# A change to a kernel

A Trainium2 kernel in raw Bass. Each change is traced through the code before it is run; then its result is given, and at the end why.

## The inputs

From the reference program:

~~~python
kernel_name = 'mk_macaron_d1_jaxref_r8_1e8380'
~~~

The reference program's inputs, by name, type and shape:

~~~text
L0_attn_x: float32 [32, 256, 128]
L0_attn_in_w1: float32 [512, 128]
L0_attn_conv_w1: float32 [256, 1, 4]
L0_attn_conv_b1: float32 [256]
L0_attn_xp_w1: float32 [40, 256]
L0_attn_dtp_w1: float32 [256, 8]
L0_attn_dtp_b1: float32 [256]
L0_attn_A_log1: float32 [256, 16]
L0_attn_Dvec1: float32 [256]
L0_attn_out_w1: float32 [128, 256]
L0_attn_in_w2: float32 [512, 128]
L0_attn_conv_w2: float32 [256, 1, 4]
L0_attn_conv_b2: float32 [256]
L0_attn_xp_w2: float32 [40, 256]
L0_attn_dtp_w2: float32 [256, 8]
L0_attn_dtp_b2: float32 [256]
L0_attn_A_log2: float32 [256, 16]
L0_attn_Dvec2: float32 [256]
L0_attn_out_w2: float32 [128, 256]
L0_ffn_gate_w: float32 [8, 128]
L0_ffn_wg: float32 [8, 512, 128]
L0_ffn_wu: float32 [8, 512, 128]
L0_ffn_wd: float32 [8, 128, 512]
~~~

## The kernel

This version passes the check below. Parts that the changes do not touch are left out, as marked.

~~~python
from contextlib import ExitStack
import concourse.bass as bass
from concourse import mybir
F32 = mybir.dt.float32
F32R = mybir.dt.float32r
I32 = mybir.dt.int32
U32 = mybir.dt.uint32
ALU = mybir.AluOpType
ACT = mybir.ActivationFunctionType
AX_X = mybir.AxisListType.X
P = 128
DMA = 16
EPS = 1e-5
# ... lines 14 to 29 left out
SP_AT = {"rows": 8}
EARLY, MIDDLE, Y_BUFS = 9, 12, 3
NSTATE = 16
POOL_UNITS = (3, 9, 15)
TURNED_UNITS = (2, 4, 6, 8, 10, 12, 14)
# ... lines 35 to 41 stand in the diff
def on_pool(n):
    return n % NSTATE in POOL_UNITS
def on_turn(n):
    return n % NSTATE in TURNED_UNITS
# ... lines 46 to 51 left out
    whole, part = divmod(n, NSTATE)
    mine = [m for m in range(NSTATE) if m not in POOL_UNITS and m not in TURNED_UNITS]
    return (u + whole) * len(mine) + sum(m < part for m in mine)
def decays_before(u, n):
# ... lines 56 to 61 stand in the diff
    eng.wait_ge(sem, value)
def macaron_kernel(nc, x, gateT, wgT, wuT, wdT, inT, xpT, dtpT, chan, outT, ident, tri, e_rank,
                   e_reset, tile_rank, dest, pad, out):
    T, D = x.shape
    L = 256
    NT = T // P
    NP = T // (2 * L)
    E = gateT.shape[1]
    I = wgT.shape[1] // E
    IC = I // P
    DI = inT.shape[2] // 2
    C = DI // P
    NS = 16
    RK = dtpT.shape[1]
    KW = 4
# ... lines 77 to 79 left out
    S = 2
    W = S * L
    G = 4
    NG = NT // G
    HT = 2
    TP = HT * P
    TILES = -(-(2 * T + E * (TP - 1)) // TP)
    TILES = -(-TILES // 4) * 4
# ... lines 88 to 90 left out
    rows = nc.dram_tensor("state_rows", [2, 2 * NS, W], F32, kind="Internal").ap()
    yt = nc.dram_tensor("token_outputs", [2 * T + 4 * TP, D], F32, kind="Internal").ap()
    with ExitStack() as ctx:
        def sb(name, shape, dt=F32):
# ... lines 95 to 97 left out
        X = sb("X", [P, NT, D])
# ... lines 99 to 110 left out
        tri_sb = sb("tri_sb", [P, P])
        ones_sb = sb("ones_sb", [P, P])
        half = sb("half", [P, NT])
        dest_sb = sb("dest_sb", [P, NT, 2])
        pad_sb = sb("pad_sb", [P, 1])
        slot_out = sb("slot_out", [P, TILES * HT], U32)
        slot_token = sb("slot_token", [P, TILES * HT], I32)
# ... lines 118 to 124 left out
        ve = sb("ve", [P, NT])
        rs = sb("rs", [P, NT])
        mean = sb("mean", [P, NT])
        best = sb("best", [P, 2, NT])
        wt = sb("wt", [P, 2, NT])
        rank_sb = sb("rank_sb", [P, E])
        er_sb = sb("er_sb", [P, E * NT])
        tn_sb = sb("tn_sb", [1, TILES])
        I1 = sb("I1", [P, 2, NT])
        cnt = sb("cnt", [P, 4, E])
        cnti = sb("cnti", [P, 2, E], I32)
        SLf = sb("SLf", [P, 2, NT])
        tef = sb("tef", [1, TILES])
        te = sb("te", [1, TILES], I32)
        R = 4
        CW = C * W
        BUF = R * (3 * CW + W) + 3 * CW
        buf = sb("buf", [P, BUF])
# ... lines 143 to 147 left out
        def carve(at, n):
            return buf[:, at:at + n]
# ... lines 150 to 154 left out
        wd_e = carve(1040, 4 * IC * D).rearrange("p (b w) -> p b w", w=IC * D)
        sg = carve(3088, 2 * 2 * TP).rearrange("p (b w) -> p b w", w=2 * TP)
        hid = carve(4112, 2 * IC * TP).rearrange("p (b w) -> p b w", w=IC * TP)
        yo = carve(6160, 4 * HT * D).rearrange("p (b h d) -> p b h d", h=HT, d=D)
        rowsN = carve(7184, 4 * G * D).rearrange("p (b t d) -> p b t d", t=G, d=D)
        xnTr = carve(9264, 2 * G * P).rearrange("p (b d) -> p b d", d=G * P)
        COLS, NB, POOL_B = TILES * HT, 8, 6
        EP = P // G
        gate_pad = carve(0, G * P).rearrange("p (j c) -> p j c", c=P)
        logitsT = carve(G * P, 2 * G * P).rearrange("p (b c) -> p b c", b=2)
        shift_all = carve(3 * G * P, NT)
        part_of = carve(10288, 2 * NT)
        col_of = carve(10416, 2 * NT)
        dest1 = carve(10544, 2 * NT)
        pad_out = carve(10672, COLS)
        empty = carve(10816, COLS)
        hot_part = carve(0, 2 * NB * P).rearrange("p (b j c) -> p b j c", j=NB, c=P)
        is_col = carve(2048, 2 * NB * COLS).rearrange("p (b j c) -> p b j c", j=NB, c=COLS)
        hot_col = carve(4352, 2 * NB * COLS).rearrange("p (b j c) -> p b j c", j=NB, c=COLS)
        LG = carve(11312, NT * E).rearrange("p (t e) -> p t e", e=E)
        O12 = carve(11824, 2 * E * NT).rearrange("p (k e t) -> p k e t", k=2, e=E)
        MK = carve(12848, E * NT).rearrange("p (e t) -> p e t", e=E)
# ... lines 177 to 183 stand in the diff
        y_in = carve(0, 8 * G * D).rearrange("p (b t k d) -> p b t k d", t=G, k=2, d=D)
        SLi = carve(10960, 2 * NT).bitcast(I32)
        SLp = carve(11088, 2 * NT).bitcast(I32)
        dA = over[:, 0:R * CW].rearrange("p (b c s t) -> p b c s t", b=R, c=C, s=S)
        hs = carve(0, R * CW).rearrange("p (b w) -> p b w", b=R)
        hC = carve(R * CW, R * CW).rearrange("p (b w) -> p b w", b=R)
        Cs = carve(2 * R * CW, R * W).rearrange("p (b w) -> p b w", b=R)
        rest = R * (2 * CW + W)
        prod = carve(rest, 2 * CW).rearrange("p (b w) -> p b w", b=2)
        Bs = carve(rest + 2 * CW, 2 * W).rearrange("p (b w) -> p b w", b=2)
# ... lines 194 to 200 stand in the diff
        bc_out = sb("bc_out", [BC, W])
        BT = I1[:, :, :].rearrange("p r (q n) -> p r q n", n=NS)
        assert G * NS == NT
# ... lines 204 to 209 left out
        bank = [pairs[i // 2][:, (i % 2) * 512:(i % 2 + 1) * 512] for i in range(8)]
# ... lines 211 to 214 left out
        def half_in(n, b):
            return 1 if b == (vector_before(0, n) - 1) % 2 else 0
        names = """
# ... lines 218 to 224 stand in the diff
            experts_done expA_done dtp_zeroed diag_ready taps_spread taps_ready parts_ready skip_ready gT_pe gT_done BT_pe BT_done duT_pe duT_done scaled_done turned0 turned1 gated du_done dve_pre
            act_pre pe_pre vareps_pre rstd_pre shift_pre res_done pe_post negA_done bcB_ready bc_copied bc_stored C_in0 C_in1 C_in2 C_in3 B_in0 B_in1 dA_ready
            dP_ready0 dP_ready1 mul_done pool_mul_done scan_done0 scan_done1 hC_ready y_done""".split()
# ... lines 228 to 230 left out
        def _(sp):
            for dst, src in [(id_sb[:, :], ident), (tri_sb[:, :], tri), (gate_sb[:, :], gateT),
                             (rank_sb[:, :], e_rank), (er_sb[:, :], e_reset), (tn_sb[:, :], tile_rank),
                             (dest_sb[:, :, :], dest)]:
                sp.dma_start(dst, src).then_inc(s["loaded_s"], DMA)
            for j in range(4):
                t0, t1 = j * NT // 4, (j + 1) * NT // 4
                sp.dma_start(X[:, t0:t1, :], x[t0 * P:t1 * P, :].rearrange("(t p) d -> p t d", p=P)
                             ).then_inc(s[f"loaded_x{j}"], DMA)
# ... lines 240 to 245 stand in the diff
                store_tokens(0, g)
            sp.wait_ge(s["dtp_zeroed"], 1)
            for dst, src in [(in_sb[:, :, :], inT.rearrange("r p n -> p r n")),
# ... lines 249 to 253 left out
                sp.dma_start(dst, src).then_inc(s["loaded_m"], DMA)
# ... lines 255 to 258 left out
            def outputs_there(m):
                for b in range(4):
                    sp.wait_ge(s[f"st{b}"], (m + 1) * TILES // 4 * HT * DMA)
# ... lines 262 to 264 left out
            def load_early(g):
                wait(sp, s["comb_done"], g - Y_BUFS + 1)
                sp.dma_start(y_pre[:, g % Y_BUFS, :, :, :], y_rows(g)).then_inc(s[f"y_pre{g % Y_BUFS}"], DMA)
            for g in range(MIDDLE):
                load_early(g)
            def store_rows(u, r):
                sp.wait_ge(s["bc_copied"], u + 1)
                sp.dma_start(rows[r, :, :], bc_out[:, :]).then_inc(s["bc_stored"], DMA)
            def fetch_C(u, r, n):
                if n == 0:
                    sp.wait_ge(s["bc_stored"], (u + 1) * DMA)
                    sp.sem_inc(s["fetch_turn"], 1)
                wait(sp, s["hC_ready"], u * NS + n + 1 - R)
                sp.dma_start(Cs[:, n % R, :], rows[r, NS + n:NS + n + 1, :].broadcast_to([P, W])
                             ).then_inc(s[f"C_in{n % R}"], DMA)
            def fetch_B(u, r, n):
                turn = pool_before(u, n)
                if n == POOL_UNITS[0]:
                    sp.wait_ge(s["bc_stored"], (u + 1) * DMA)
                    sp.sem_inc(s["fetch_turn"], 1)
                wait(sp, s["pool_mul_done"], turn - 1)
                sp.dma_start(Bs[:, turn % 2, :], rows[r, n:n + 1, :].broadcast_to([P, W])
                             ).then_inc(s[f"B_in{turn % 2}"], DMA)
            def pair_rows(p, last):
                for r in range(2):
                    u = p * 2 + r
                    for n in range(NS):
# ... lines 292 to 302 left out
                        if r == 1 and n == SP_AT["rows"] and MIDDLE + Y_BUFS + p < NG:
# ... lines 304 to 308 left out
            for g in range(MIDDLE, MIDDLE + Y_BUFS):
                load_early(g)
            pair_rows(0, False)
# ... lines 312 to 325 stand in the diff
                    if g >= 4:
                        sp.wait_ge(s["comb_done"], NG + g - 3)
                    sp.dma_start(y_in[:, g % 4, :, :, :], y_rows(g)).then_inc(s[f"y_in{g % 4}"], DMA)
                if g >= 3:
                    h = g - 3
                    sp.wait_ge(s["comb_done"], NG + h + 1)
                    sp.dma_start(out[h * G * P:(h + 1) * G * P, :].rearrange("(t p) d -> p t d", p=P),
                                 X[:, h * G:(h + 1) * G, :]).then_inc(s["stored"], DMA)
            sp.wait_ge(s["stored"], NG * DMA)
        @block.gpsimd
        def _(pool):
            pool.memset(ones_sb[:, :], 1.0).then_inc(s["consts"], 1)
# ... lines 338 to 348 stand in the diff
                    wait(pool, s["hot_pe"], m * NBATCH + k - 1)
                    pool.tensor_tensor(hot_col[:, k % 2, 0:POOL_B, :], is_col[:, k % 2, 0:POOL_B, :],
                                       dest1[:, k * NB:k * NB + POOL_B].unsqueeze(2).broadcast_to([P, POOL_B, COLS]),
                                       ALU.mult).then_inc(s["hot_pool"], 1)
# ... lines 353 to 368 left out
                for b in range(4):
                    pool.wait_ge(s[f"xn_stored{b}"], (m + 1) * NG // 4 * DMA)
# ... lines 371 to 378 left out
            def rstd(p):
                pool.wait_ge(s["dve_norm"], done(DVE_NORM, "aggr", p))
                pool.sem_inc(s["rstd_turn"], 1)
                pool.tensor_scalar(ve[:, G:2 * G], MV[:, :, 0], -1.0, None, ALU.mult)
                pool.tensor_scalar(ve[:, 0:G], MV[:, :, 1], EPS, None, ALU.add).then_inc(s["vareps_pre"], 1)
                pool.wait_ge(s["vareps_pre"], p + 1)
                pool.tensor_tensor(rs[:, 0:G], ve[:, 0:G], half[:, 0:G], ALU.pow).then_inc(s["rstd_pre"], 1)
                pool.wait_ge(s["rstd_pre"], p + 1)
                pool.tensor_tensor(shift[:, :], ve[:, G:2 * G], rs[:, 0:G], ALU.mult).then_inc(s["shift_pre"], 1)
            def product(p, r, n):
# ... lines 389 to 397 left out
                pool.tensor_tensor(prod[:, k, :].rearrange("p (c w) -> p c w", c=C),
                                   du[r].rearrange("p (c w) -> p c w", c=C),
                                   Bs[:, k, :].unsqueeze(1).broadcast_to([P, C, W]),
                                   ALU.mult).then_inc(s["pool_mul_done"], 1)
            def times_C(p, r, n):
# ... lines 403 to 408 left out
                pool.tensor_tensor(hC[:, b, :].rearrange("p (c w) -> p c w", c=C),
                                   hs[:, b, :].rearrange("p (c w) -> p c w", c=C),
                                   Cs[:, b, :].unsqueeze(1).broadcast_to([P, C, W]),
                                   ALU.mult).then_inc(s["hC_ready"], 1)
# ... lines 413 to 422 left out
            def size_times_input(p, r):
                pool.wait_ge(s["dve_pre"], done(DVE_PRE, f"delta{r}", p))
                pool.tensor_tensor(du[r], delta[r], xc[r], ALU.mult).then_inc(s["du_done"], 1)
# ... lines 426 to 433 left out
        def _(dve):
            V = nc.vector
            seq = [0]
            def chain(ins, name="route_dve", count=0):
                if name == "route_dve":
                    seq[0] += 1
                    count = seq[0]
                ins.then_inc(s[name], 1)
                dve.wait_ge(s[name], count)
            dve.wait_ge(s["loaded_s"], 7 * DMA)
            dve.wait_ge(s["consts"], 2)
            V.tensor_copy(sel[0:LOW, :], id_sb[0:LOW, 0:BC])
            chain(V.tensor_copy(sel[LOW:ROWS, :], id_sb[LOW:ROWS, LOW:LOW + BC]))
            iota = bank[5][:, 0:COLS]
# ... lines 448 to 453 stand in the diff
                ins.then_inc(s["gate_spread"], 1)
                def stats(g):
# ... lines 456 to 529 stand in the diff
                chain(V.tensor_scalar(cnti[:, 0, :], CS3[:, :, NT - 1], float(TP - 1), None, ALU.add))
                chain(V.tensor_scalar(cnti[:, 1, :], cnti[:, 0, :], TP.bit_length() - 1, None, ALU.logical_shift_right))
                chain(V.tensor_copy(cnt[:, 0, :], cnti[:, 1, :]))
# ... lines 533 to 540 stand in the diff
                    chain(V.tensor_reduce(SLf[:, k, :], O12[:, k, :, :].rearrange("p e t -> p t e"), AX_X, ALU.add))
                chain(V.tensor_copy(SLi.rearrange("p (t k) -> p t k", k=2), SLf[:, :, :].rearrange("p k t -> p t k")))
                chain(V.tensor_scalar(SLp, SLi, P - 1, None, ALU.bitwise_and))
                chain(V.tensor_copy(part_of, SLp))
# ... lines 545 to 547 left out
                for k in range(NBATCH):
                    js = slice(k * NB, (k + 1) * NB)
                    wait(dve, s["hot_pool"], m * NBATCH + k - 1)
                    wait(dve, s["hot_act"], m * NBATCH + k - 1)
                    V.tensor_tensor(is_col[:, k % 2, :, :], iota.unsqueeze(1).broadcast_to([P, NB, COLS]),
                                    col_of[:, js].unsqueeze(2).broadcast_to([P, NB, COLS]),
                                    ALU.is_equal).then_inc(s["is_col"], 1)
                    wait(dve, s["hot_pe"], m * NBATCH + k - 1)
                    V.tensor_tensor(hot_part[:, k % 2, :, :], iota[:, 0:P].unsqueeze(1).broadcast_to([P, NB, P]),
                                    part_of[:, js].unsqueeze(2).broadcast_to([P, NB, P]),
                                    ALU.is_equal).then_inc(s["hot_part"], 1)
# ... lines 559 to 570 left out
                def low_x(i, b):
                    dve.wait_ge(s["xhi_act"], m * TILES + i + 1)
                    wait(dve, s["up_pe"], 2 * (m * TILES + i) - 2)
                    V.tensor_tensor(x_lo[:, b, :], bank[6][:, 0:TP], x_hi[:, b, :].bitcast(F32),
                                    ALU.subtract).then_inc(s["xlo_dve"], 1)
                def expert_of(i):
                    return dve.value_load(te[0:1, bass.ds(i, 1)], min_val=0, max_val=E - 1)
                def low_w(i, q, e):
# ... lines 579 to 584 left out
                    V.tensor_copy(wd_e[:, q, :].rearrange("p (c d) -> p c d", d=D),
                                  wd_sb[:, bass.ds(e * IC, IC), :]).then_inc(s["wlo_dve"], 1)
                def hidden(i, b, h):
# ... lines 588 to 591 left out
                    V.tensor_tensor(hid[:, b, h * 2 * TP:(h + 1) * 2 * TP], sg[:, h, :], bank[2 + h][:, :],
                                    ALU.mult).then_inc(s["hid_dve"], 1)
# ... lines 594 to 611 left out
            def combine(m, g, rows):
                for k in range(2):
# ... lines 614 to 618 left out
                    if k == 0:
                        dve.wait_ge(s["comb_first"], m * NG + g + 1)
# ... lines 621 to 632 left out
            for r in range(2):
                for c in range(C):
                    cols = slice(c * P, (c + 1) * P)
# ... lines 636 to 664 left out
            def split_lo(p, r):
                dve.wait_ge(s["act_pre"], done(ACT_PRE, f"hi{r}", p))
                V.tensor_tensor(BCs[r][LOW:ROWS, :], bank[6][LOW:ROWS, :], BCs[r][LOW:ROWS, :].bitcast(F32),
                                ALU.subtract).then_inc(s["dve_pre"], 1)
            def step_size(p, r):
                dve.wait_ge(s["act_pre"], done(ACT_PRE, f"ln{r}", p))
                V.scalar_tensor_tensor(out=delta[r], in0=pairs[3][:, :], scalar=0.0, in1=tmp, op0=ALU.max,
                                       op1=ALU.add).then_inc(s["dve_pre"], 1)
# ... lines 673 to 678 left out
            def product(p, r, n):
# ... lines 680 to 684 left out
                for c in range(C):
                    wait(dve, s[f"scan_done{c}"], N)
                    V.tensor_tensor(bank[c], du[r][:, c * W:(c + 1) * W], B_bank[vector_before(0, n) % 2], ALU.mult).then_inc(s["mul_done"], 1)
            def scan(p, r, n):
# ... lines 689 to 704 left out
                for c in range(C):
# ... lines 706 to 712 left out
                    V.tensor_tensor_scan(hs[:, b, w], dA[:, b, c, :, :].rearrange("p s t -> p (s t)"),
                                         source, 0.0, ALU.mult, ALU.add).then_inc(s[f"scan_done{c}"], 1)
# ... lines 715 to 754 left out
            dve.wait_ge(s["hC_ready"], 2 * NP * NS)
            dve.wait_ge(s["res_done"], 2 * NP - 1)
# ... lines 757 to 760 left out
            for g in range(NG):
                combine_group(g, g % 4, g // 4)
            dve.wait_ge(s["comb_done"], 2 * NG)
        @block.scalar
        def _(act):
            A = nc.scalar
            def moe(m):
                def evacuate(g):
                    act.wait_ge(s["xt_done"], m * NG + g + 1)
# ... lines 770 to 776 stand in the diff
                        at = g * G + t
                        ins = A.activation(rowsN[:, g % 4, t, :], X[:, at, :], ACT.Identity,
                                           bias=shift_all[:, at:at + 1], scale=rs[:, at:at + 1])
                    ins.then_inc(s["xn_act"], 1)
# ... lines 781 to 787 stand in the diff
                                 bank[6].rearrange("p (t j e) -> p j t e", t=G, j=4)[:, :, :, 0:E],
                                 ACT.Copy).then_inc(s["logits_act"], 1)
                if m == 1:
                    act.wait_ge(s["res_done"], 2 * NP)
                normalise_rows(0)
                normalise_rows(1)
                for g in range(NG):
                    evacuate(g)
                    if g + 2 < NG:
# ... lines 797 to 807 left out
                A.activation(SLf[:, 1, :], SLf[:, 0, :], ACT.Exp).then_inc(s["route_act"], 1)
# ... lines 809 to 817 left out
                def high_x(i, b):
                    act.wait_ge(s["turned_pe"], m * TILES + i + 1)
                    wait(act, s["up_pe"], 2 * (m * TILES + i) - 2)
                    A.activation(x_hi[:, b, :], bank[6][:, 0:TP], ACT.Copy).then_inc(s["xhi_act"], 1)
# ... lines 822 to 829 left out
                def silu(i, h):
# ... lines 831 to 833 left out
                    A.activation(sg[:, h, :], bank[h][:, :], ACT.Silu).then_inc(s["silu_act"], 1)
                def copy_out(i, q, k):
                    act.wait_ge(s["down_pe"], m * TILES + i + 1)
                    wait(act, s[f"st{q}"], (m * (TILES // 4) + k) * HT * DMA)
                    A.activation(yo[:, q, :, :], bank[7][:, 0:HT * D].rearrange("p (h d) -> p h d", h=HT),
                                 ACT.Copy).then_inc(s["yo_act"], 1)
# ... lines 840 to 861 left out
            A.activation(negA[:, :, :, :], ch[:, :, :, ALOG:ALOG + NS], ACT.Exp).then_inc(s["expA_done"], 1)
# ... lines 863 to 865 left out
            def normalise(p):
                act.wait_ge(s["shift_pre"], p + 1)
                wait(act, s["xt_pre"], p)
                for t in range(G):
                    ins = A.activation(xn4[:, t, :], X[:, bass.ds(p * G + t, 1), :].rearrange("p t d -> p (t d)"),
                                       ACT.Identity, bias=shift[:, t:t + 1], scale=rs[:, t:t + 1])
                ins.then_inc(s["act_norm"], 1)
            def copy_gated(u):
                for h in range(2):
                    act.wait_ge(s["gT_pe"], 2 * u + h + 1)
                    A.activation(gat[:, h * W:(h + 1) * W], bank[6 + h], ACT.Copy).then_inc(s["gT_done"], 1)
            def normT(p):
                act.wait_ge(s["xt_pre"], p + 1)
                wait(act, s["pe_pre"], done(PE_PRE, "z1_1", p - 1))
                src = bank[7].rearrange("p (s t) -> p s t", s=S)
                A.activation(xnT[:, 0, :, :], src, ACT.Copy).then_inc(s["act_norm"], 1)
                A.activation(xnT[:, 1, :, ::-1], src, ACT.Copy).then_inc(s["act_norm"], 1)
# ... lines 883 to 908 left out
            def residual(u, p):
                act.wait_ge(s["pe_post"], 2 * u + 2)
                A.activation(X[:, p * G:(p + 1) * G, :], bank[6].rearrange("p (t d) -> p t d", t=G),
                             ACT.Copy).then_inc(s["res_done"], 1)
# ... lines 913 to 928 left out
            def columns_of_B(u):
                act.wait_ge(s["BT_pe"], u + 1)
                A.activation(BT[:, u % 2, :, :], bank[7][:, 0:G * NS].rearrange("p (q n) -> p q n", n=NS),
                             ACT.Copy).then_inc(s["BT_done"], 1)
            def copy_duT(u, k):
# ... lines 934 to 936 left out
                A.activation(duT[:, 2 * k:2 * k + 2, :], bank[7].rearrange("p (q d) -> p q d", q=2),
                             ACT.Copy).then_inc(s["duT_done"], 1)
# ... lines 939 to 1005 left out
            residual(2 * NP - 1, NP - 1)
            act.wait_ge(s["res_done"], 2 * NP)
            moe(1)
        @block.tensor
        def _(pe):
            M = nc.tensor
            pe.wait_ge(s["loaded_s"], 7 * DMA)
            pe.wait_ge(s["consts"], 2)
            def moe(m):
# ... lines 1015 to 1020 stand in the diff
                    ins.then_inc(s["xt_done"], 1)
                def logits(g):
                    q, j = g // 4, g % 4
# ... lines 1024 to 1030 stand in the diff
                    wait(pe, s["logits_act"], m * 4 + q)
# ... lines 1032 to 1038 stand in the diff
                        turn(g + 1)
                    logits(g)
# ... lines 1041 to 1055 stand in the diff
                    pe.wait_ge(s["hot_pool"], m * NBATCH + k + 1)
                    pe.wait_ge(s["hot_act"], m * NBATCH + k + 1)
                    for j in range(NB):
                        ins = M.matmul(bank[4][:, 0:COLS], hot_part[:, k % 2, j, :], hot_col[:, k % 2, j, :],
# ... lines 1060 to 1069 left out
                def product(bk, b, at):
                    for c in range(2):
                        cols = slice(at + c * P, at + (c + 1) * P)
# ... lines 1073 to 1115 left out
            def turn_norm(p):
                pe.wait_ge(s["act_norm"], done(ACT_NORM, "xn", p))
# ... lines 1118 to 1121 left out
                ins.then_inc(s["xt_pre"], 1)
            def convolve(p, r, c, j0, taps):
                if j0 == 0:
                    pe.wait_ge(s["act_norm"], done(ACT_NORM, "xnTrev", p))
                    if c == 1:
                        wait(pe, s["duT_done"], 2 * (2 * p + r))
                    else:
                        wait(pe, s["res_done"], 2 * p + r - 2)
# ... lines 1130 to 1146 left out
            def turn_gated(u, r):
                pe.wait_ge(s["gated"], u + 1)
                for h in range(S):
                    if u + 2 < 2 * NP:
                        pe.wait_ge(s["dve_pre"], done(DVE_PRE, f"delta{r}", (u + 2) // 2))
                    else:
                        pe.wait_ge(s["duT_done"], 2 * 2 * NP)
                        pe.wait_ge(s["gT_done"], 2 * u)
                        pe.wait_ge(s["res_done"], u)
# ... lines 1156 to 1202 left out
            def turn_du(u, r, k):
# ... lines 1204 to 1207 left out
                for q in (2 * k, 2 * k + 1):
                    for c in range(C):
                        at = (q % 2) * C * P + c * P
# ... lines 1211 to 1223 left out
            def skip(p, r):
# ... lines 1225 to 1229 left out
                for q in range(G):
                    for c in range(C):
                        at = (q % 2) * DI + c * P
# ... lines 1233 to 1235 left out
            def sum_states(p, r, n):
                N = p * 2 * NS + r * NS + n
                pe.wait_ge(s["hC_ready"], N + 1)
                for q in range(G):
                    for c in range(C):
                        at = (q % 2) * DI + c * P
# ... lines 1242 to 1332 left out
def kernel(**inputs):
# ... lines 1334 to 1338 left out
    T, D = x.shape[0] * x.shape[1], x.shape[2]
    wg, wu, wd = a["ffn_wg"], a["ffn_wu"], a["ffn_wd"]
    E, I, _ = wg.shape
    NT, IC = T // P, I // P
    NS, RK = a["attn_A_log1"].shape[1], a["attn_dtp_w1"].shape[1]
    DI = a["attn_A_log1"].shape[0]
    C = DI // P
# ... lines 1346 to 1349 left out
    def rows_twice(w):
        one = np.concatenate([w[RK:], w[:RK]], 0)
# ... lines 1352 to 1383 left out
        args.append(nc.dram_tensor(name, v.shape, mybir.dt.from_np(v.dtype), kind="ExternalInput").ap())
# ... lines 1385 to 1388 left out
~~~

## The check

Each version is built for the chip and then run in the instruction-level simulator with its race detector on. The run must end, and the outputs must be finite and agree with the reference within bounds. A version can fail by a data race, a semaphore race, a deadlock, NaN or inf, wrong values, a read of memory that it has not written, or a refusal by the build. The simulator fills memory that was never written with NaN and refuses most reads of bytes that still belong to an earlier tile.

## Change 1, to the kernel above

~~~diff
--- before.py
+++ after.py
@@ -35,7 +35,8 @@
 SCALE_AT = {0.5: (0, 4), 1.5: (0, 6), 3.0: (0, 8), 6.0: (0, 10), 9.0: (0, 12), 12.0: (0, 14), 15.5: (1, 2)}
 MUL_AT = {0: 3, 4: 9, 11: 15}
 FETCH_C, FETCH_B, DECAY_LEAD = 3, 7, 3
-ACT_TILES = 2
+ACT_TILES, POOL_TILE = 2, 3
+CHUNKS = (0, 1, 4, 8, 12, 16)
 def pool_before(u, n):
     whole, part = divmod(n, NSTATE)
     return (u + whole) * len(POOL_UNITS) + sum(m < part for m in POOL_UNITS)
@@ -56,6 +57,8 @@
     return u * NSTATE + n - pool_before(u, n)
 def done(steps, name, turn):
     return turn * len(steps) + steps.index(name) + 1
+def chunk_of(g):
+    return max(c for c, first in enumerate(CHUNKS) if first <= g)
 def wait(eng, sem, value):
     if isinstance(value, int) and value <= 0:
         return
@@ -177,7 +180,8 @@
         CS = carve(13360, E * NT)
         ST = carve(13872, NT * 6).rearrange("p (t k) -> p t k", k=6)
         tc8 = buf[0:1, 14256:14256 + TILES * E].rearrange("p (t e) -> p t e", e=E)
-        assert 14256 + TILES * E <= BUF
+        before = carve(14256 + TILES * E, P)
+        assert 14256 + TILES * E + P <= BUF
         y_pre = wd_sb[:, 0:Y_BUFS * G * 2, :].rearrange("p (b t k) d -> p b t k d", t=G, k=2)
         duT = wd_sb[:, Y_BUFS * G * 2:, :].rearrange("p (q c) d -> p q (c d)", c=C)
         assert E * IC == Y_BUFS * G * 2 + G * C
@@ -194,7 +198,7 @@
         tmp = over[:, R * CW:(R + 1) * CW]
         xnT = carve(rest + 3 * CW, 2 * W).rearrange("p (b s t) -> p b s t", b=2, s=S)
         gat = carve(rest + 4 * CW, CW)
-        assert rest + 5 * CW + 2 * KW * DI == BUF and 14256 + TILES * E <= BUF - 2 * KW * DI
+        assert rest + 5 * CW + 2 * KW * DI == BUF and 14256 + TILES * E + P <= BUF - 2 * KW * DI
         tapW = carve(BUF - 2 * KW * DI, 2 * KW * DI).rearrange("p (r j d) -> p r j d", r=2, j=KW)
         tap_diag = carve(BUF - 2 * KW * DI, 2 * KW * DI).rearrange("p (k j d) -> p k j d", k=2 * C, j=KW)
         BCs = [sb(f"BCs{r}", [ROWS, W], F32R) for r in (0, 1)]
@@ -218,7 +222,7 @@
             fetch_turn rstd_turn out_turn aggr_turn loaded_x0 loaded_x1 loaded_x2 loaded_x3 loaded_s loaded_m
             loaded_w pad_in y_pre0 y_pre1 y_pre2 y_in0 y_in1 y_in2 y_in3 consts xn_stored0 xn_stored1 xn_stored2 xn_stored3 iota_done
             hot_pe hot_part is_col hot_pool hot_act ids_ready
-            gate_spread shift_all_done xn_act lT_pe lT_act lback_pe stats_done dve_norm act_norm xt_pre vareps_done rstd_done xn_done xt_done xnT_done
+            gate_spread shift_all_done xn_act lT_pe lT_act lback_pe stats_done dve_norm act_norm xt_pre rstd_done xn_done xn_pool moment before_done xt_done xnT_done
             logit_done logits_act route_dve route_pe route_act xin0 xin1 xin2
             xin3 st0 st1 st2 st3 turned_pe xhi_act xlo_dve whi_act wlo_dve gate_pe up_pe
             silu_act hid_dve down_pe yo_act comb_done comb_first stored diff_done mask_done slots_done
@@ -240,6 +244,7 @@
             def store_tokens(m, g):
                 sp.wait_ge(s["xn_done"], m * NG + g + 1)
                 sp.wait_ge(s["xn_act"], m * NG + g + 1)
+                sp.wait_ge(s["xn_pool"], m * NG + g + 1)
                 sp.dma_start(xn_rows[g * G * P:(g + 1) * G * P, :].rearrange("(t p) d -> p t d", p=P),
                              rowsN[:, g % 4, :, :]).then_inc(s[f"xn_stored{g % 4}"], DMA)
             for g in range(NG):
@@ -312,14 +317,14 @@
             for p in range(1, NP - 1):
                 pair_rows(p, False)
             pair_rows(NP - 1, True)
+            for g in range(NG):
+                store_tokens(1, g)
             sp.wait_ge(s["gated"], 2 * NP)
             sp.dma_start(wg_sb, wgT).then_inc(s["loaded_w"], DMA)
             sp.dma_start(wu_sb, wuT).then_inc(s["loaded_w"], DMA)
             sp.wait_ge(s["scaled_done"], turned_before(2 * NP, 0))
             sp.wait_ge(s["comb_done"], NG)
             sp.dma_start(wd_sb[:, :, :], wdT).then_inc(s["loaded_w"], DMA)
-            for g in range(NG):
-                store_tokens(1, g)
             outputs_there(1)
             for g in range(NG + 3):
                 if g < NG:
@@ -338,11 +343,40 @@
             pool.memset(half[:, :], -0.5).then_inc(s["consts"], 1)
             pool.memset(dtp_sb[:, :, :], 0.0).then_inc(s["dtp_zeroed"], 1)
             pool.dma_start(pad_sb[:, :], pad).then_inc(s["pad_in"], DMA)
+            moment_steps = [0]
+            def then(ins):
+                moment_steps[0] += 1
+                ins.then_inc(s["moment"], 1)
+                pool.wait_ge(s["moment"], moment_steps[0])
             def moe(m):
-                for j in range(4):
-                    cols = slice(j * NT // 4, (j + 1) * NT // 4)
-                    pool.wait_ge(s["vareps_done"], m * 4 + j + 1)
-                    pool.tensor_tensor(rs[:, cols], ve[:, cols], half[:, cols], ALU.pow).then_inc(s["rstd_done"], 1)
+                def moments(c):
+                    q = slice(CHUNKS[c] * G, CHUNKS[c + 1] * G)
+                    pool.wait_ge(s["stats_done"], m * NG + CHUNKS[c + 1])
+                    pool.tensor_tensor(mean[:, q], ST[:, q, 1], ST[:, q, 4], ALU.add)
+                    pool.tensor_tensor(SLf[:, 0, q], ST[:, q, 2], ST[:, q, 5], ALU.add)
+                    then(pool.tensor_tensor(ve[:, q], ST[:, q, 1], ST[:, q, 4], ALU.subtract))
+                    pool.tensor_scalar(mean[:, q], mean[:, q], 0.5, None, ALU.mult)
+                    then(pool.tensor_tensor(ve[:, q], ve[:, q], ve[:, q], ALU.mult))
+                    pool.tensor_scalar(SLf[:, 0, q], SLf[:, 0, q], 1.0 / D, EPS, ALU.mult, ALU.add)
+                    then(pool.tensor_scalar(ve[:, q], ve[:, q], 0.25, None, ALU.mult))
+                    then(pool.tensor_tensor(ve[:, q], ve[:, q], SLf[:, 0, q], ALU.add))
+                    pool.tensor_tensor(rs[:, q], ve[:, q], half[:, q], ALU.pow).then_inc(s["rstd_done"], 1)
+                def normalise(g):
+                    at = g * G + POOL_TILE
+                    wait(pool, s["xt_done"], m * NG + g - 3)
+                    wait(pool, s[f"xn_stored{g % 4}"], (m * NG + g) // 4 * DMA)
+                    pool.tensor_scalar(rowsN[:, g % 4, POOL_TILE, :], X[:, at, :], mean[:, at:at + 1],
+                                       rs[:, at:at + 1], ALU.subtract, ALU.mult).then_inc(s["xn_pool"], 1)
+                moments(0)
+                for c in range(len(CHUNKS) - 1):
+                    if c + 1 < len(CHUNKS) - 1:
+                        moments(c + 1)
+                    if c == 0:
+                        pool.wait_ge(s["rstd_done"], m * (len(CHUNKS) - 1) + 1)
+                        if m == 1:
+                            pool.wait_ge(s["res_done"], 2 * NP)
+                    for g in range(CHUNKS[c], CHUNKS[c + 1]):
+                        normalise(g)
                 NBATCH = 2 * NT // NB
                 for k in range(NBATCH):
                     pool.wait_ge(s["is_col"], m * NBATCH + k + 1)
@@ -448,6 +482,7 @@
             def moe(m):
                 if m == 1:
                     dve.wait_ge(s["hC_ready"], 2 * NP * NS)
+                V.tensor_scalar(before[:, :], tri_sb[:, :], 1.0, None, ALU.subtract).then_inc(s["before_done"], 1)
                 chain(V.memset(gate_pad[:, :, :], 0.0))
                 for j in range(G):
                     ins = V.tensor_copy(gate_pad[:, j, j * EP:j * EP + E], gate_sb[:, :])
@@ -456,74 +491,72 @@
                     for t in range(G):
                         ins = V.bn_stats(ST[:, bass.ds(g * G + t, 1), :], X[:, bass.ds(g * G + t, 1), :])
                     ins.then_inc(s["stats_done"], 1)
-                def moments(j):
+                def statistics(c):
                     if m == 0:
-                        dve.wait_ge(s[f"loaded_x{j}"], DMA)
-                    for g in range(j * NG // 4, (j + 1) * NG // 4):
+                        dve.wait_ge(s[f"loaded_x{CHUNKS[c] // 4}"], DMA)
+                    for g in range(CHUNKS[c], CHUNKS[c + 1]):
                         stats(g)
-                    dve.wait_ge(s["stats_done"], m * NG + (j + 1) * NG // 4)
-                    q = slice(j * NT // 4, (j + 1) * NT // 4)
-                    chain(V.tensor_tensor(mean[:, q], ST[:, q, 1], ST[:, q, 4], ALU.add))
-                    chain(V.tensor_tensor(ve[:, q], ST[:, q, 1], ST[:, q, 4], ALU.subtract))
-                    chain(V.tensor_scalar(mean[:, q], mean[:, q], 0.5, None, ALU.mult))
-                    chain(V.scalar_tensor_tensor(out=ve[:, q], in0=ve[:, q], scalar=0.25, in1=ve[:, q],
-                                                 op0=ALU.mult, op1=ALU.mult))
-                    chain(V.tensor_tensor(SLf[:, 0, q], ST[:, q, 2], ST[:, q, 5], ALU.add))
-                    chain(V.scalar_tensor_tensor(out=ve[:, q], in0=SLf[:, 0, q], scalar=1.0 / D, in1=ve[:, q],
-                                                 op0=ALU.mult, op1=ALU.add))
-                    V.tensor_scalar(ve[:, q], ve[:, q], EPS, None, ALU.add).then_inc(s["vareps_done"], 1)
-                def normalise(g, rows):
-                    for t in range(ACT_TILES, G):
-                        ins = V.tensor_scalar(rows[:, t:t + 1, :], X[:, bass.ds(g * G + t, 1), :],
-                                              mean[:, bass.ds(g * G + t, 1)], rs[:, bass.ds(g * G + t, 1)],
-                                              ALU.subtract, ALU.mult)
-                    return ins
                 def normalise_for_logits(g):
                     wait(dve, s["xt_done"], m * NG + g - 3)
                     wait(dve, s[f"xn_stored{g % 4}"], (m * NG + g) // 4 * DMA)
-                    normalise(g, rowsN[:, g % 4, :, :]).then_inc(s["xn_done"], 1)
-                moments(0)
-                for j in range(4):
-                    if j < 3:
-                        moments(j + 1)
-                    if m == 1 and j == 0:
-                        dve.wait_ge(s["res_done"], 2 * NP)
-                    dve.wait_ge(s["rstd_done"], m * 4 + j + 1)
-                    q = slice(j * NT // 4, (j + 1) * NT // 4)
+                    for t in range(ACT_TILES, POOL_TILE):
+                        at = g * G + t
+                        ins = V.tensor_scalar(rowsN[:, g % 4, t, :], X[:, at, :], mean[:, at:at + 1],
+                                              rs[:, at:at + 1], ALU.subtract, ALU.mult)
+                    ins.then_inc(s["xn_done"], 1)
+                def constants():
+                    dve.wait_ge(s["iota_done"], m + 1)
+                    chain(V.tensor_copy(slot_token[:, :], iota))
+                    chain(V.tensor_scalar(slot_token[:, :], slot_token[:, :], 7, None, ALU.bitwise_and))
+                    chain(V.tensor_copy(pad_out, slot_token[:, :]))
+                    dve.wait_ge(s["pad_in"], DMA)
+                    chain(V.tensor_scalar(pad_out, pad_out, float(P), pad_sb[:, 0:1], ALU.mult, ALU.add))
+                    chain(V.tensor_scalar(pad_out, pad_out, 1.0, None, ALU.add))
+                    chain(V.tensor_scalar(dest1, dest_sb[:, :, :].rearrange("p t k -> p (t k)"), 1.0, None, ALU.add))
+                def choose(q):
+                    dve.wait_ge(s["logits_act"], m * 4 + q + 1)
+                    ts = slice(q * NT // 4, (q + 1) * NT // 4)
+                    shape = [P, E, NT // 4]
+                    LGq, LGe = LG[:, ts, :], LG[:, ts, :].rearrange("p t e -> p e t")
+                    ranks = rank_sb[:, :].unsqueeze(2).broadcast_to(shape)
+                    for k in range(2):
+                        one = O12[:, k, :, ts]
+                        chain(V.tensor_reduce(best[:, k, ts], LGq, AX_X, ALU.max))
+                        chain(V.tensor_tensor(one, LGe, best[:, k, ts].unsqueeze(1).broadcast_to(shape), ALU.is_equal))
+                        chain(V.tensor_tensor(one, one, ranks, ALU.mult))
+                        chain(V.tensor_reduce(I1[:, k, ts], one.rearrange("p e t -> p t e"), AX_X, ALU.max))
+                        chain(V.tensor_tensor(one, ranks, I1[:, k, ts].unsqueeze(1).broadcast_to(shape), ALU.is_equal))
+                        if k == 0:
+                            chain(V.scalar_tensor_tensor(out=LGq, in0=one.rearrange("p e t -> p t e"), scalar=-3e38,
+                                                         in1=LGq, op0=ALU.mult, op1=ALU.add))
+                    chain(V.tensor_tensor(MK[:, :, ts], O12[:, 0, :, ts], O12[:, 1, :, ts], ALU.add), "mask_done",
+                          m * 4 + q + 1)
+                NCH = len(CHUNKS) - 1
+                statistics(0)
+                for c in range(NCH):
+                    if c + 1 < NCH:
+                        statistics(c + 1)
+                    if c == 0:
+                        constants()
+                        if m == 1:
+                            dve.wait_ge(s["res_done"], 2 * NP)
+                    dve.wait_ge(s["rstd_done"], m * NCH + c + 1)
+                    q = slice(CHUNKS[c] * G, CHUNKS[c + 1] * G)
                     V.scalar_tensor_tensor(out=shift_all[:, q], in0=mean[:, q], scalar=-1.0, in1=rs[:, q],
                                            op0=ALU.mult, op1=ALU.mult).then_inc(s["shift_all_done"], 1)
-                    for g in range(j * NG // 4, (j + 1) * NG // 4):
+                    for g in range(CHUNKS[c], CHUNKS[c + 1]):
                         normalise_for_logits(g)
-                dve.wait_ge(s["iota_done"], m + 1)
-                chain(V.tensor_copy(slot_token[:, :], iota))
-                chain(V.tensor_scalar(slot_token[:, :], slot_token[:, :], 7, None, ALU.bitwise_and))
-                chain(V.tensor_copy(pad_out, slot_token[:, :]))
-                dve.wait_ge(s["pad_in"], DMA)
-                chain(V.tensor_scalar(pad_out, pad_out, float(P), pad_sb[:, 0:1], ALU.mult, ALU.add))
-                chain(V.tensor_scalar(pad_out, pad_out, 1.0, None, ALU.add))
-                chain(V.tensor_scalar(dest1, dest_sb[:, :, :].rearrange("p t k -> p (t k)"), 1.0, None, ALU.add))
-                dve.wait_ge(s["logits_act"], (m + 1) * 4)
-                LGe = LG[:, :, :].rearrange("p t e -> p e t")
-                for k in range(2):
-                    one = O12[:, k, :, :]
-                    chain(V.tensor_reduce(best[:, k, :], LG[:, :, :], AX_X, ALU.max))
-                    chain(V.tensor_tensor(one, LGe, best[:, k, :].unsqueeze(1).broadcast_to([P, E, NT]),
-                                          ALU.is_equal))
-                    chain(V.tensor_tensor(one, one, rank_sb[:, :].unsqueeze(2).broadcast_to([P, E, NT]), ALU.mult))
-                    chain(V.tensor_reduce(I1[:, k, :], one.rearrange("p e t -> p t e"), AX_X, ALU.max))
-                    chain(V.tensor_tensor(one, rank_sb[:, :].unsqueeze(2).broadcast_to([P, E, NT]),
-                                          I1[:, k, :].unsqueeze(1).broadcast_to([P, E, NT]), ALU.is_equal))
-                    if k == 0:
-                        chain(V.scalar_tensor_tensor(out=LG[:, :, :], in0=one.rearrange("p e t -> p t e"),
-                                                     scalar=-3e38, in1=LG[:, :, :], op0=ALU.mult, op1=ALU.add))
-                chain(V.tensor_tensor(MK[:, :, :], O12[:, 0, :, :], O12[:, 1, :, :], ALU.add), "mask_done", m + 1)
+                    if c >= 3:
+                        choose(c - 3)
+                choose(2)
+                choose(3)
                 chain(V.tensor_tensor(SLf[:, 0, :], best[:, 1, :], best[:, 0, :], ALU.subtract), "diff_done", m + 1)
                 dve.wait_ge(s["route_act"], m + 1)
                 chain(V.tensor_scalar(SLf[:, 0, :], SLf[:, 1, :], 1.0, None, ALU.add))
                 chain(V.reciprocal(SLf[:, 0, :], SLf[:, 0, :]))
                 chain(V.tensor_scalar(wt[:, 0, :], SLf[:, 0, :], 0.5, None, ALU.mult))
                 chain(V.tensor_tensor(wt[:, 1, :], wt[:, 0, :], SLf[:, 1, :], ALU.mult))
-                dve.wait_ge(s["route_pe"], 2 * m + 2)
+                dve.wait_ge(s["route_pe"], 4 * (m + 1))
                 tot = bank[7][:, 0:E * NT]
                 chain(V.tensor_tensor_scan(CS[:, :], er_sb[:, :], tot, 0.0, ALU.mult, ALU.add))
                 CS3 = CS[:, :].rearrange("p (e t) -> p e t", e=E)
@@ -533,8 +566,7 @@
                 chain(V.tensor_tensor_scan(cnt[:, 1, :], ones_sb[:, 0:E], cnt[:, 0, :], 0.0, ALU.mult, ALU.add))
                 chain(V.tensor_tensor(cnt[:, 2, :], cnt[:, 1, :], cnt[:, 0, :], ALU.subtract))
                 chain(V.tensor_scalar(cnt[:, 3, :], cnt[:, 2, :], float(TP), None, ALU.mult))
-                chain(V.tensor_tensor(CS[:, :], CS[:, :], tot, ALU.subtract))
-                chain(V.tensor_tensor(CS[:, :], CS[:, :], bank[6][:, 0:E * NT], ALU.add))
+                chain(V.tensor_tensor(CS[:, :], CS[:, :], bank[2][:, 0:E * NT], ALU.add))
                 chain(V.tensor_tensor(CS3, CS3, cnt[:, 3, :].unsqueeze(2).broadcast_to([P, E, NT]), ALU.add))
                 for k in range(2):
                     chain(V.tensor_tensor(O12[:, k, :, :], O12[:, k, :, :], CS3, ALU.mult))
@@ -770,7 +802,7 @@
                     wait(act, s["lT_pe"], m * NG + g - 1)
                     A.activation(xnTr[:, g % 2, :], bank[g % 2], ACT.Copy).then_inc(s["xnT_done"], 1)
                 def normalise_rows(g):
-                    act.wait_ge(s["shift_all_done"], m * 4 + g // (NG // 4) + 1)
+                    act.wait_ge(s["shift_all_done"], m * (len(CHUNKS) - 1) + chunk_of(g) + 1)
                     wait(act, s["xt_done"], m * NG + g - 3)
                     wait(act, s[f"xn_stored{g % 4}"], (m * NG + g) // 4 * DMA)
                     for t in range(ACT_TILES):
@@ -781,7 +813,7 @@
                 def copy_logitsT(q):
                     act.wait_ge(s["lT_pe"], (m * 4 + q + 1) * G)
                     wait(act, s["lback_pe"], m * 4 + q - 1)
-                    A.activation(logitsT[:, q % 2, :], bank[4 + q % 2], ACT.Copy).then_inc(s["lT_act"], 1)
+                    A.activation(logitsT[:, q % 2, :], bank[4 - q % 2], ACT.Copy).then_inc(s["lT_act"], 1)
                 def copy_logits(q):
                     act.wait_ge(s["lback_pe"], m * 4 + q + 1)
                     A.activation(LG[:, q * 4 * G:(q + 1) * 4 * G, :].rearrange("p (j t) e -> p j t e", j=4),
@@ -1015,6 +1047,7 @@
                 def turn(g):
                     pe.wait_ge(s["xn_done"], m * NG + g + 1)
                     pe.wait_ge(s["xn_act"], m * NG + g + 1)
+                    pe.wait_ge(s["xn_pool"], m * NG + g + 1)
                     wait(pe, s["xnT_done"], m * NG + g - 1)
                     for t in range(G):
                         ins = M.transpose(bank[g % 2][:, t * P:(t + 1) * P], rowsN[:, g % 4, t, :], id_sb[:, :])
@@ -1024,7 +1057,7 @@
                     pe.wait_ge(s["xnT_done"], m * NG + g + 1)
                     if j == 0:
                         wait(pe, s["lT_act"], m * 4 + q - 1)
-                    M.matmul(bank[4 + q % 2], gate_pad[:, j, :], xnTr[:, g % 2, :],
+                    M.matmul(bank[4 - q % 2], gate_pad[:, j, :], xnTr[:, g % 2, :],
                              start=(j == 0), stop=(j == 3)).then_inc(s["lT_pe"], 1)
                 def turn_logits(q):
                     pe.wait_ge(s["lT_act"], m * 4 + q + 1)
@@ -1032,7 +1065,19 @@
                     for t in range(G):
                         ins = M.transpose(bank[6][:, t * P:(t + 1) * P], logitsT[:, q % 2, t * P:(t + 1) * P], id_sb[:, :])
                     ins.then_inc(s["lback_pe"], 1)
+                def rank(q):
+                    pe.wait_ge(s["mask_done"], m * 4 + q + 1)
+                    ts = slice(q * NT // 4, (q + 1) * NT // 4)
+                    for bk, w in ((bank[7], ones_sb), (bank[2], before)):
+                        ins = M.matmul(bk.rearrange("p (e t) -> p e t", e=E)[:, :, ts], w[:, :], MK[:, :, ts],
+                                       start=True, stop=True)
+                    ins.then_inc(s["route_pe"], 1)
+                M.matmul(bank[5][:, 0:P], ones_sb[:, :], tri_sb[:, :], start=True, stop=True)
+                M.matmul(bank[5][:, P:COLS], ones_sb[:, :], tri_sb[:, 0:COLS - P], start=True, stop=False)
+                M.matmul(bank[5][:, P:COLS], ones_sb[:, :], ones_sb[:, 0:COLS - P], start=False,
+                         stop=True).then_inc(s["iota_done"], 1)
                 pe.wait_ge(s["gate_spread"], m + 1)
+                pe.wait_ge(s["before_done"], m + 1)
                 turn(0)
                 for g in range(NG):
                     if g + 1 < NG:
@@ -1041,15 +1086,8 @@
                     if g % 4 == 0 and g:
                         turn_logits(g // 4 - 1)
                 turn_logits(3)
-                pe.wait_ge(s["logits_act"], (m + 1) * 4)
-                M.matmul(bank[5][:, 0:P], ones_sb[:, :], tri_sb[:, :], start=True, stop=True)
-                M.matmul(bank[5][:, P:COLS], ones_sb[:, :], tri_sb[:, 0:COLS - P], start=True, stop=False)
-                M.matmul(bank[5][:, P:COLS], ones_sb[:, :], ones_sb[:, 0:COLS - P], start=False,
-                         stop=True).then_inc(s["iota_done"], 1)
-                pe.wait_ge(s["mask_done"], m + 1)
-                flat = MK[:, :, :].rearrange("p e t -> p (e t)")
-                M.matmul(bank[6][:, 0:E * NT], tri_sb[:, :], flat, start=True, stop=True).then_inc(s["route_pe"], 1)
-                M.matmul(bank[7][:, 0:E * NT], ones_sb[:, :], flat, start=True, stop=True).then_inc(s["route_pe"], 1)
+                for q in range(4):
+                    rank(q)
                 NBATCH = 2 * NT // NB
                 for k in range(NBATCH):
                     pe.wait_ge(s["hot_part"], m * NBATCH + k + 1)
~~~

### Trace

1. Inventory, in diff order.
- Constants: `POOL_TILE` = 3, `CHUNKS` = (0,1,4,8,12,16), and `chunk_of`.
- `before = carve(14256 + TILES * E, P)`: a new 128-column window of `buf`.
- Semaphores: `vareps_done` goes; `xn_pool`, `moment` and `before_done` come.
- SP: `store_tokens` also waits on `xn_pool`, and the m=1 stores move ahead of the weight loads.
- Pool: takes over the moments (`mean`, `SLf`, `ve`) and tile 3 of each group in `rowsN`.
- DVE: writes `before` at the start of `moe`, calls `constants` early, runs `choose(q)` per quarter, and reads the rank from bank 2.
- ACT: `shift_all_done` is counted by chunk; `logitsT` comes from bank `4 - q % 2`.
- PE: the iota matmuls on bank 5 move to the front; `rank(q)` writes banks 7 and 2 by quarter.

2. Sizes. NT=64, since `G * NS == NT`; T=8192. With E=8, TILES = ceil((16384+2040)/256) = 72 and COLS=144. E·NT = 512 fills one bank. `before` is columns 14832 to 14960. With C=2 and W=512, CW=1024 and R=4, so BUF = 4·3584+3072 = 17408. BUF − 2·KW·DI = 15360, so both asserts hold.

3. Deadlock over the chunks? DVE runs `statistics(0)` and `statistics(1)`, so `stats_done` reaches 4. Pool `moments(0)` needs 1 and `moments(1)` needs 4, after which `rstd_done` is 1, then 2. At c=0 DVE needs 1 and normalises group 0. In the middle, c=3 covers groups 8 to 11 on lookup, since CHUNKS[3]=8. `choose(0)` then needs `logits_act` = 1, hence `turn_logits(0)`, which follows `logits(4)` and `turn(5)`; groups 0 to 11 are already issued by DVE. At c=4 (groups 12 to 15) `choose(1)` needs `turn(9)`. `choose(2)` and `choose(3)` come after all groups. The counts close.

4. Input loads at m=0: `CHUNKS[c] // 4` gives 0,0,1,2,3, and each chunk lies inside one x load. Pool reads X only after `stats_done`. This holds.

5. Constants. `chain` waits keep `slot_token` and `pad_out` in order. At m=0, DVE `constants` needs `iota_done` ≥ 1, and PE now issues it before its `gate_spread` wait, so there is no cycle. For m=1 the bank 5 write comes before any wait in `moe`. PE's `sum_states` has by then waited on all `hC_ready`, and `turn_gated` on `gated`. Further users of bank 5 may be in left-out lines, so this stays slightly open.

6. Rank arithmetic. Bank 7 receives the column totals and bank 2 receives (tri−1)ᵀ·MK, which is the exclusive prefix minus the totals. `CS + bank[2]` therefore equals the removed subtract and add. Each `rank(q)` has start=True on its own columns; per the Trainium skill's PSUM page the start clears bits and not data, so earlier quarters survive. `route_pe` gains one per quarter, and the wait on 4(m+1) matches. `mask_done` at m·4+q+1 matches.

7. Banks 3 and 4 for `logitsT`: q=0,1,2,3 use 4,3,4,3, guarded by `lT_act`. Bank 2 is free of them. Moving `logitsT` off bank 5 matches the early iota, which must survive.

8. Pool operands. All are in SBUF, so the ban on PSUM is respected. `ve` goes from subtract, `then`, square, `then`, times 0.25, `then`, plus SLf, `then`, to pow. `mean` is scaled after a wait on a later Pool instruction, and each core keeps its own partitions. `normalise` waits on `rstd_done` for chunk 0; for c = 1 to 3, the next chunk's `moments` ran before with further `then` waits, and the last chunk's pow is covered by the `xt_done` wait in `normalise`, since PE's `turn(8)` has waited on an `xn_pool` that Pool raises after that pow.

9. SP order at m=1. The stores need `xn_done`, `xn_act` and `xn_pool`, none of which needs `loaded_w` on the printed lines. Moving them forward makes no cycle.

10. Is the memory under `before` free when DVE writes it? In `moe(1)`:
`dve.wait_ge(s["hC_ready"], 2 * NP * NS)` and then `V.tensor_scalar(before[:, :], ...)`. Other windows there: `gat = carve(rest + 4 * CW, CW)`, where rest = 4·(2048+512) = 10240, so `gat` is 14336 to 15360. `before`, 14832 to 14960, lies wholly inside it: 16 columns in the h=0 half (14336 to 14848) and 112 in the h=1 half (14848 to 15360).

11. Who uses `gat` last? ACT `copy_gated(u)` writes `gat[:, h * W:(h + 1) * W]` from bank 6+h after `gT_pe` ≥ 2u+h+1. PE makes those in `turn_gated`, after `gated` ≥ u+1. The last unit is u = 2NP−1. Its gated output needs the sum over all its states, and `sum_states` waits on `hC_ready` up to 2·NP·NS. So the last `copy_gated` comes after the very event DVE waits for. The residual then follows through `pe_post`, giving `res_done` = 2NP.

12. Does another wait on DVE cover it? Before that phase stands `dve.wait_ge(s["res_done"], 2 * NP - 1)`, which covers the unit before the last only. The wait for 2NP stands inside `moe`, at c=0 after `statistics(0)`, `statistics(1)` and `constants()`, well after the `before` write. Even if DVE itself makes the last `gated`, the PE transpose, the ACT copy and PE's use of `gat` come later and unordered with this write. The calls at 757 to 760 are left out, but a wait for 2NP there would leave the printed later one idle.

13. Were the old windows clear of this? `ST` ends at 14256, below 14336; `gate_pad` is in `hs`, finished by `hC_ready`. `tc8` reaches into `gat`, but is used in routing, after the 2NP wait. Only `before` reaches `gat` too early. PE's wait on `before_done` orders the read after DVE's write, not against ACT's copy.

14. Weighing. The certain fault is the DVE write of `before` beside ACT's writes of `gat` for the last unit, with nothing between them in either direction. If the copy lands later, `before` holds gated data and ranks would be wrong, but the race detector meets the unordered pair first. The bank 5 question is weaker. The forecast is a data race on `buf` columns 14832 to 14960 at the start of the second MoE.

Verdict before the run: it fails with a data race (chance of passing: 6 in 100).

### Result

The version failed with a data race.

~~~text
RaceCondition: Single-core race (core 0)
WRITE(buf) without proper synchronization with prior op WRITE(buf) which is DVE instruction #2641, but this WRITE is only synchronized with DVE instructions through #2640.
Prior Instruction I-12861 : DVE TensorTensor wait:S[pe_post]>=62 out=[dt.float32@buf_set+14336:[[17408, 128], [1, 512]]] in=[dt.float32@bank4_5_set:[[1024, 128], [1, 512]], dt.float32@wgu_set+5120:[[8192, 128], [1, 512]]] op=AluOpType.mult 
Current Instruction I-12866 : DVE TensorScalarPtr wait:S[hC_ready]>=512 out=[dt.float32@buf_set+14832:[[17408, 128], [1, 128]]] in=[dt.float32@tri_sb_set:[[128, 128], [1, 128]], 1] op0=AluOpType.subtract reverse0=False op1=AluOpType.bypass reverse1=False apply_transpose=False is_tensor_scalar_addr=False is_scalar_tensor_tensor=False is_tensor_tensor_scan=False negate_second_output=False  update:S[before_done]++1
~~~

## Trying a fix

Steps 10 to 12 found it. Current I-12866 writes `before` at 14832, waiting only for `hC_ready` 512. Prior I-12861, DVE's own gated product, covers `gat` 14336 to 14848, so 16 columns overlap. The write needs the printed `res_done` wait for 2·NP = 32 ahead of it.

~~~diff
--- before.py
+++ after.py
@@ -483,5 +483,4 @@
                 if m == 1:
                     dve.wait_ge(s["hC_ready"], 2 * NP * NS)
-                V.tensor_scalar(before[:, :], tri_sb[:, :], 1.0, None, ALU.subtract).then_inc(s["before_done"], 1)
                 chain(V.memset(gate_pad[:, :, :], 0.0))
                 for j in range(G):
@@ -541,4 +540,5 @@
                         if m == 1:
                             dve.wait_ge(s["res_done"], 2 * NP)
+                        V.tensor_scalar(before[:, :], tri_sb[:, :], 1.0, None, ALU.subtract).then_inc(s["before_done"], 1)
                     dve.wait_ge(s["rstd_done"], m * NCH + c + 1)
                     q = slice(CHUNKS[c] * G, CHUNKS[c + 1] * G)
~~~

`res_done` 32 follows the last `pe_post`, hence likely every DVE, ACT and PE use of `gat`. No cycle arises: PE issues the iota matmuls before waiting for `before_done`, and `turn(0)` needs DVE's later `xn_done` anyway. The counts stay one per `moe`. The remaining risk is a second fault behind this one, in the early bank 5 write, the quartered ranks or the Pool moments. Chance of passing: 80 in 100.

The patched version passed the check.

The pass confirms that the write of `before` now follows the last unit's work on `gat`; that `res_done` covers every such use rests on left-out lines, as "likely" admits. It cures the fault, untested on a chip. It gives up the write's overlap with that work, and delays it in `moe(0)` too, behind `constants()`. A `res_done` wait at the old place would also serve, but would hold back the first statistics.

## Why change 1 failed

The rule, from the message: two writes of one byte by DVE still need synchronization. A wait for the last state products does not say that the last unit has finished with `gat`. Before the change the printed early writes of `moe(1)` stayed clear of `gat`; `tc8`, which shares its bytes, is by step 13 used only after the wait for 2·NP.

A chip could be harmed too, by the code: PE's `turn_gated` presumably reads `gat` (its transposes are left out) and ACT's `copy_gated` writes it after `gated`, while the failing version wrote `before` ahead of DVE's wait for `res_done`. Either the last unit's data or `before` could be spoiled (not run).

The trace in hindsight. The forecast was right, and steps 10 to 12 decided it.

Step 14 puts the fault at "the DVE write of `before` beside ACT's writes of `gat`" and is false where it says that "the race detector meets the unordered pair first": the reported prior write is DVE's own. The ACT pair follows from the code but was not reported. Step 12 passed over the DVE pair with "Even if DVE itself makes the last `gated`", and its dismissal of lines 757 to 760 was a guess.

Step 5 left bank 5 open. The patched version keeps those matmuls early, and the check raised nothing there.

To carry over. When a new carve of a shared buffer is written at a phase start, list every window over those bytes and check that the waits before the write cover every engine's last read and write of each, the writer's own engine included. A wait that frees one window, here `hs`, need not free another, here `gat`.
